# Gather index prefetch for the first ring of layer-0 chunks, the reworked `gather` helper, and the pacing of the injection-buffer zeroing

A Trainium2 kernel in raw Bass, reviewed for correctness before it was run.

## The reference

~~~python
import numpy as np
import jax
import jax.numpy as jnp
def _softmax(x, axis=-1):
    return jax.nn.softmax(x, axis=axis)
def _gelu(x):
    return jax.nn.gelu(x, approximate=True)
def _silu(x):
    return jax.nn.silu(x)
def _sigmoid(x):
    return jax.nn.sigmoid(x)
def _layernorm(x, axis=-1, eps=1e-05):
    m = jnp.mean(x, axis=axis, keepdims=True)
    v = jnp.var(x, axis=axis, keepdims=True)
    return (x - m) / jnp.sqrt(v + eps)
def _scatter_add(tgt, idx, src, axis=0):
    return tgt.at[idx].add(src)
def _segment_sum(src, seg, n):
    return jax.ops.segment_sum(src, seg, n)
kernel_name = 'mk_gnn_resnorm_d2_gnn_r32_dec835'
def setup_inputs(seed: int=0):
    np.random.seed(seed)
    _w = jnp.asarray
    def _rec_inputs():
        import jax
        import jax.numpy as jnp
        _gk = jax.random.key(seed)
        x = -0.000202 + 1 * jax.random.normal(jax.random.fold_in(_gk, 1), (3125, 64), jnp.float32)
        src = jax.random.randint(jax.random.fold_in(_gk, 2), (100000,), 0, 3125, jnp.int32)
        dst = jax.random.randint(jax.random.fold_in(_gk, 3), (100000,), 0, 3125, jnp.int32)
        _o = jnp.argsort(dst, stable=True)
        src = src[_o]
        dst = dst[_o]
        edge_attr_16 = -0.00010739 + 0.99994 * jax.random.normal(jax.random.fold_in(_gk, 12), (100000, 16), jnp.float32)
        edge_attr_32 = -8.62073e-06 + 0.999901 * jax.random.normal(jax.random.fold_in(_gk, 13), (100000, 32), jnp.float32)
        edge_type_3 = jax.random.randint(jax.random.fold_in(_gk, 14), (100000,), 0, 3, jnp.int32)
        node_type_2 = jax.random.randint(jax.random.fold_in(_gk, 15), (3125,), 0, 2, jnp.int32)
        return (x, src, dst, edge_attr_16, edge_attr_32, edge_type_3, node_type_2)
    x, src, dst, edge_attr_16, edge_attr_32, edge_type_3, node_type_2 = _rec_inputs()
    def _L0_gnn_setup():
        import jax, jax.numpy as jnp
        import numpy as np
        N, M = (3125, 25000)
        F_IN, F_E, H = (64, 16, 64)
        T_NODE, T_EDGE = (2, 3)
        HEAD_DIM = 16.0
        def _node_proj(x, W, b, node_type):
            p = jnp.einsum('nf,tfh->tnh', x, W) + b[:, None, :]
            return jnp.take_along_axis(p, node_type[None, :, None], axis=0)[0]
        key = jax.random.key(seed)
        ks = jax.random.split(key, 16)
        inp = {'x': jax.random.normal(ks[0], (N, F_IN), jnp.float32), 'edge_feat': jax.random.normal(ks[1], (M, F_E), jnp.float32), 'node_type': jax.random.randint(ks[2], (N,), 0, T_NODE, jnp.int32), 'edge_src': jax.random.randint(ks[3], (M,), 0, N, jnp.int32), 'edge_dst': jax.random.randint(ks[4], (M,), 0, N, jnp.int32), 'edge_type': jax.random.randint(ks[5], (M,), 0, T_EDGE, jnp.int32)}
        s_n = 1.0 / np.sqrt(F_IN)
        s_e = 1.0 / np.sqrt(F_E)
        for i, name in enumerate(['W1', 'W2', 'W3', 'W4']):
            inp[name] = jax.random.normal(ks[6 + i], (T_NODE, F_IN, H), jnp.float32) * s_n
            inp['b' + name[1]] = jax.random.normal(ks[10 + i], (T_NODE, H), jnp.float32) * 0.01
        inp['W5'] = jax.random.normal(ks[14], (T_EDGE, F_E, H), jnp.float32) * s_e
        inp['b5'] = jax.random.normal(ks[15], (T_EDGE, H), jnp.float32) * 0.01
        return inp
    _L0_gnn_all = _L0_gnn_setup()
    _L0_gnn_in = {k: v for k, v in _L0_gnn_all.items() if k in ('W1', 'b1', 'W2', 'b2', 'W3', 'b3', 'W4', 'b4', 'W5', 'b5')}
    del _L0_gnn_all
    def _L1_gnn_setup():
        import jax, jax.numpy as jnp
        import numpy as np
        N_NODES = 3125
        N_EDGES = 31250
        D_NODE = 64
        D_EDGE = 32
        D_OUT = 64
        EPS = 1e-07
        BETA = 1.0
        key = jax.random.key(seed)
        ks = jax.random.split(key, 6)
        node_feats = jax.random.normal(ks[0], (N_NODES, D_NODE), dtype=jnp.float32)
        edge_feats = jax.random.normal(ks[1], (N_EDGES, D_EDGE), dtype=jnp.float32)
        src = jax.random.randint(ks[2], (N_EDGES,), 0, N_NODES, dtype=jnp.int32)
        dst = jax.random.randint(ks[3], (N_EDGES,), 0, N_NODES, dtype=jnp.int32)
        We = jax.random.normal(ks[4], (D_EDGE, D_OUT), dtype=jnp.float32) / np.sqrt(D_EDGE)
        be = jnp.zeros((D_OUT,), dtype=jnp.float32)
        Wm = jax.random.normal(ks[5], (D_NODE, D_OUT), dtype=jnp.float32) / np.sqrt(D_NODE)
        bm = jnp.zeros((D_OUT,), dtype=jnp.float32)
        return {'node_feats': node_feats, 'edge_feats': edge_feats, 'src': src, 'dst': dst, 'We': We, 'be': be, 'Wm': Wm, 'bm': bm}
    _L1_gnn_all = _L1_gnn_setup()
    _L1_gnn_in = {k: v for k, v in _L1_gnn_all.items() if k in ('We', 'be', 'Wm', 'bm')}
    del _L1_gnn_all
    return {'x': x, 'src': src, 'dst': dst, 'edge_attr_16': edge_attr_16, 'edge_attr_32': edge_attr_32, 'edge_type_3': edge_type_3, 'node_type_2': node_type_2, 'L0_gnn_W1': _L0_gnn_in['W1'], 'L0_gnn_b1': _L0_gnn_in['b1'], 'L0_gnn_W2': _L0_gnn_in['W2'], 'L0_gnn_b2': _L0_gnn_in['b2'], 'L0_gnn_W3': _L0_gnn_in['W3'], 'L0_gnn_b3': _L0_gnn_in['b3'], 'L0_gnn_W4': _L0_gnn_in['W4'], 'L0_gnn_b4': _L0_gnn_in['b4'], 'L0_gnn_W5': _L0_gnn_in['W5'], 'L0_gnn_b5': _L0_gnn_in['b5'], 'L1_gnn_We': _L1_gnn_in['We'], 'L1_gnn_be': _L1_gnn_in['be'], 'L1_gnn_Wm': _L1_gnn_in['Wm'], 'L1_gnn_bm': _L1_gnn_in['bm']}
def reference(x, src, dst, edge_attr_16, edge_attr_32, edge_type_3, node_type_2, L0_gnn_W1, L0_gnn_b1, L0_gnn_W2, L0_gnn_b2, L0_gnn_W3, L0_gnn_b3, L0_gnn_W4, L0_gnn_b4, L0_gnn_W5, L0_gnn_b5, L1_gnn_We, L1_gnn_be, L1_gnn_Wm, L1_gnn_bm):
    import jax
    import jax.numpy as jnp
    def _L0_gnn_ref(x, edge_feat, W1, b1, W2, b2, W3, b3, W4, b4, W5, b5, node_type, edge_src, edge_dst, edge_type):
        import jax, jax.numpy as jnp
        import numpy as np
        N, M = (3125, 25000)
        F_IN, F_E, H = (64, 16, 64)
        T_NODE, T_EDGE = (2, 3)
        HEAD_DIM = 16.0
        def _node_proj(x, W, b, node_type):
            p = jnp.einsum('nf,tfh->tnh', x, W) + b[:, None, :]
            return jnp.take_along_axis(p, node_type[None, :, None], axis=0)[0]
        n = x.shape[0]
        h1 = _node_proj(x, W1, b1, node_type)
        h2 = _node_proj(x, W2, b2, node_type)
        h3 = _node_proj(x, W3, b3, node_type)
        h4 = _node_proj(x, W4, b4, node_type)
        w5e = jnp.einsum('mf,mfh->mh', edge_feat, W5[edge_type]) + b5[edge_type]
        num = jnp.sum(h3[edge_dst] * (h4[edge_src] + w5e), axis=-1)
        score = jax.nn.softmax((num / jnp.sqrt(HEAD_DIM))[:, None], axis=-1)[:, 0]
        msg = score[:, None] * (h2[edge_src] + w5e)
        out = h1 + jax.ops.segment_sum(msg, edge_dst, num_segments=n)
        return out
    def _L1_gnn_ref(node_feats, edge_feats, src, dst, We, be, Wm, bm):
        import jax, jax.numpy as jnp
        import numpy as np
        N_NODES = 3125
        N_EDGES = 31250
        D_NODE = 64
        D_EDGE = 32
        D_OUT = 64
        EPS = 1e-07
        BETA = 1.0
        n = node_feats.shape[0]
        m = node_feats[src] + (edge_feats @ We + be)
        m = jax.nn.relu(m) + EPS
        z = m * BETA
        zmax = jax.ops.segment_max(z, dst, num_segments=n)
        ez = jnp.exp(z - zmax[dst])
        denom = jax.ops.segment_sum(ez, dst, num_segments=n)
        a = ez / denom[dst]
        agg = jax.ops.segment_sum(m * a, dst, num_segments=n)
        feats = node_feats + agg
        return feats @ Wm + bm
    x = _layernorm(x + _L0_gnn_ref(x, edge_attr_16, L0_gnn_W1, L0_gnn_b1, L0_gnn_W2, L0_gnn_b2, L0_gnn_W3, L0_gnn_b3, L0_gnn_W4, L0_gnn_b4, L0_gnn_W5, L0_gnn_b5, node_type_2, src, dst, edge_type_3), axis=-1)
    x = _layernorm(x + _L1_gnn_ref(x, edge_attr_32, src, dst, L1_gnn_We, L1_gnn_be, L1_gnn_Wm, L1_gnn_bm), axis=-1)
    return x
_drawn_inputs = setup_inputs
def setup_inputs(seed=0):
    import zlib
    import numpy as np
    out = dict(_drawn_inputs(seed))
    spreads = {'L1_gnn_be': (0.0, 0.1), 'L1_gnn_bm': (0.0, 0.1)}
    factors = {'L0_gnn_b1': 53.308}
    for name, (base, spread) in spreads.items():
        noise = np.random.default_rng([zlib.crc32(name.encode()), seed]).standard_normal(out[name].shape)
        drawn = base * np.exp(spread * noise) if base else spread * noise
        out[name] = jnp.asarray(drawn.astype(out[name].dtype))
    for name, factor in factors.items():
        out[name] = (out[name] * factor).astype(out[name].dtype)
    return out
~~~

## The kernel before

This version passed the check below.

Parts that the change does not touch are left out, as marked.

~~~python
import concourse.bass as bass
from concourse import mybir
from contextlib import ExitStack
N_NODES = 3125
N_EDGES = 100000
C = 64
F0, F1 = 16, 32
T_EDGE = 3
P = 128
NP = 125
NT = N_NODES // NP
CH = 512
TILES = CH // P
CHUNKS = 2 * -(-N_EDGES // (4 * CH))
HALF = CHUNKS * CH
EP = 2 * HALF
ROW = 256
ROWS = EP // ROW
PER_P = EP // P
CUT_ROW = 2 * (HALF - 1)
DUMP = EP
EPS = 1e-7
LN_EPS = 1e-5
GROUPS = 5
GT = NT // GROUPS
ZEROINGS = 28
ZEROINGS_EARLY = 6
RING = 4
NT_DVE = 12
W_ORDER = ((C, 3 * C), (3 * C, 4 * C), (0, C))
BIG = 1e30
def gnn_program(nc, t, out):
    f32, bf16, i32 = mybir.dt.float32, mybir.dt.bfloat16, mybir.dt.int32
    ALU, ACT, AX = mybir.AluOpType, mybir.ActivationFunctionType, mybir.AxisListType
    ctx = ExitStack()
    with ctx:
        def sb(name, shape, dt=f32):
            return ctx.enter_context(nc.sbuf_tensor(name, shape, dt))
        def pb(name, cols):
            return ctx.enter_context(nc.psum_tensor(name, [P, cols], f32))
        def sem(name):
            return ctx.enter_context(nc.semaphore(name))
        def sems(name):
            return [sem(f"{name}_{s}") for s in range(2)]
        def scratch(name, shape, dt=f32):
            return nc.dram_tensor(name, shape, dt).ap()
        d_keep = scratch("d_keep", [1, EP], bf16)
        d_pen = scratch("d_pen", [1, EP], bf16)
        d_type = scratch("d_type", [1, EP], bf16)
        d_h24 = scratch("d_h24", [N_NODES, 2 * C])
        d_h3 = scratch("d_h3", [N_NODES, C])
        d_inj = scratch("d_inj", [EP + NP * NT, C])
        d_run0 = scratch("d_run0", [EP, C])
        d_x1 = scratch("d_x1", [N_NODES, C])
        d_run1 = scratch("d_run1", [EP, 2 * C])
        d_max = scratch("d_max", [C * HALF, 1])
# ... lines 57 to 71 left out
        H = sb("H", [NP, NT, 4 * C])
        node_i = sb("node_i", [NP, NT], i32)
        node = sb("node", [NP, NT])
        keys = sb("keys", [NP, ROWS], i32)
        full_rows = sb("full_rows", [NP, NT])
        row_i = sb("row_i", [NP, NT], i32)
        block1 = sb("block1", [P, NT * ROW])
        found = block1[0:NP, :].bitcast(i32).rearrange("p (i k) -> p i k", i=NT)
        ntype_i = sb("ntype_i", [C + 1, N_NODES], i32)
        le = [sb(f"le{k}", [NP, ROWS], bf16) for k in range(4)]
        sign = [sb(f"sign{k}", [NP, ROWS], bf16) for k in range(2)]
# ... lines 83 to 87 left out
        last = sb("last", [NP, NT])
        last_i = sb("last_i", [NP, NT], i32)
        tmp_n = sb("tmp_n", [NP, NT])
        first_i = sb("first_i", [NP, NT], i32)
        mid_i = sb("mid_i", [NP, 2], i32)
        mid = sb("mid", [NP, 2])
        mid_same = sb("mid_same", [NP, 1])
        cross = sb("cross", [NP, NT])
        not_cross = sb("not_cross", [NP, NT])
        fix = sb("fix", [16, C])
        mb_col = sb("mb_col", [NP, 1])
        lane_i = sb("lane_i", [C, 1], i32)
        lane = sb("lane", [C, 1])
        mb_i = sb("mb_i", [C, 1], i32)
        max_ab = sb("max_ab", [C, 2])
        max_ab_wide = sb("max_ab_wide", [C, 2, NP])
        dst_i = sb("dst_i", [P, PER_P], i32)
        prev_i = sb("prev_i", [P, PER_P], i32)
        type_i = sb("type_i", [P, PER_P], i32)
        dst_step = sb("dst_step", [P, PER_P])
        keep_r = sb("keep_r", [P, PER_P], bf16)
        pen_r = sb("pen_r", [P, PER_P], bf16)
        type_r = sb("type_r", [P, PER_P], bf16)
        idx = [sb(f"idx{s}", [P, 2 * TILES], i32) for s in range(2)]
        rows0 = [sb(f"rows0_{s}", [P, TILES, 2, 2 * C]) for s in range(2)]
        rows1 = [r[:, :, :, :].rearrange("p j h c -> p (j h c)")[:, 0:TILES * 2 * C].rearrange("p (j h c) -> p j h c", j=TILES, h=2)
                 for r in rows0]
        rows0 += [block1[:, k * 4 * CH // 2:(k + 1) * 4 * CH // 2].rearrange("p (j h c) -> p j h c", j=TILES, h=2) for k in range(RING - 2)]
        types = [sb(f"types{s}", [P, CH], bf16) for s in range(2)]
        feat = [sb(f"feat{s}", [P, CH]) for s in range(2)]
        featm = [sb(f"featm{s}", [P, CH]) for s in range(2)]
        keep = [sb(f"keep{s}", [P, CH], bf16) for s in range(2)]
        inj = [sb(f"inj{s}", [P, TILES, 2 * C]) for s in range(2)]
        keep_late = [sb(f"keep_late{s}", [P, CH], bf16) for s in range(2)]
        h3d = [sb(f"h3d{s}", [P, CH]) for s in range(2)]
        prod = [sb(f"prod{s}", [P, CH]) for s in range(2)]
        q2_sb = [sb(f"q2_sb{s}", [P, CH]) for s in range(2)]
        prob_wide = [sb(f"prob_wide{s}", [P, TILES, 2, C]) for s in range(2)]
        msg = [sb(f"msg{s}", [P, CH]) for s in range(2)]
        run = [sb(f"run{s}", [P, CH]) for s in range(2)]
        score, diff, expo, prob = ([sb(f"{n}{s}", [P, TILES, 2, 1]) for s in range(2)] for n in ("score", "diff", "expo", "prob"))
        top, total, inv = ([sb(f"{n}{s}", [P, TILES, 2]) for s in range(2)] for n in ("top", "total", "inv"))
        stage0 = [sb(f"stage0_{s}", [P, TILES, 2 * C]) for s in range(2)]
# ... lines 131 to 155 left out
        featsT = [sb(f"featsT{s}", [C + 1, NP]) for s in range(2)]
        wide = [pb(f"wide{s}", 2 * CH) for s in range(2)]
        bank = [pb(f"bank{b}", CH) for b in range(4)]
        q2 = [w[:, 0:CH] for w in wide]
        q4 = [w[:, CH:2 * CH] for w in wide]
        p_inj, p_num, p_prob, p_out0 = bank
        p_m, p_out1 = bank[0:2], wide
        s_const, s_nodes, s_edges = sem("s_const"), sem("s_nodes"), sem("s_edges")
        s_wzero, s_weights, s_ones = sem("s_wzero"), sem("s_weights"), sem("s_ones")
        s_keys, s_iota, s_zeros = sem("s_keys"), sem("s_iota"), sem("s_zeros")
        s_half, s_signs = sem("s_half"), sem("s_signs")
        s_w31 = sem("s_w31")
        s_typed, s_proj, s_sel = sem("s_typed"), sem("s_proj"), sem("s_sel")
        s_h24, s_h3, s_rowlists, s_lists = sem("s_h24"), sem("s_h3"), sem("s_rowlists"), sem("s_lists")
        s_row_i, s_found, s_end, s_shift = sem("s_row_i"), [sem(f"s_found_{g}") for g in range(GROUPS)], sem("s_end"), sem("s_shift")
        s_first_i, s_last_i, s_injzero, s_inj = sem("s_first_i"), sem("s_last_i"), sem("s_injzero"), sem("s_inj")
        s_fix, s_fixed, s_mbcol, s_mbps, s_mb_i = sem("s_fix"), sem("s_fixed"), sem("s_mbcol"), sem("s_mbps"), sem("s_mb_i")
        s_vec = sem("s_vec")
        s_chunks = sem("s_chunks")
        idx_in, got_rows, feat_in, keep_in, inj_in = sems("idx_in"), sems("got_rows"), sems("feat_in"), sems("keep_in"), sems("inj_in")
        masked, q4_ready, q2_ready, injT = sems("masked"), sems("q4_ready"), sems("q2_ready"), sems("injT")
        keep_copied, q2_copied, h3_ready, prod_ready = sems("keep_copied"), sems("q2_copied"), sems("h3_ready"), sems("prod_ready")
        num_ready, score_ready, diff_ready = sems("num_ready"), sems("score_ready"), sems("diff_ready")
        exps_ready, prob_ready = sems("exps_ready"), sems("prob_ready")
        softmax_step = sems("softmax_step")
        wide_ready, probT, msg_ready = sems("wide_ready"), sems("probT"), sems("msg_ready")
        run_ready, runT, staged, stored = sems("run_ready"), sems("runT"), sems("staged"), sems("stored")
        s_cut0, s_square, s_squared, s_var, s_sqrt, s_x1, s_x1_out = (sem("s_cut0"), sem("s_square"), sem("s_squared"),
                                                                      sem("s_var"), sem("s_sqrt"), sem("s_x1"), sem("s_x1_out"))
        s_got = [sem(f"s_got_{g}") for g in range(GROUPS)]
        idx1_in, got1_rows, feat1_in, pen_in = sems("idx1_in"), sems("got1_rows"), sems("feat1_in"), sems("pen_in")
        z_ready, relu_ready, m_ready = sems("z_ready"), sems("relu_ready"), sems("m_ready")
        max_ready = sems("max_ready")
        shift_ready, y_ready = sems("shift_ready"), sems("y_ready")
        updown_ready, decay_ready, expm_ready = sems("updown_ready"), sems("decay_ready"), sems("expm_ready")
        mexp_ready, s_run, n_run, run1T, staged1, stored1, max_out = (sems("mexp_ready"), sems("s_run"), sems("n_run"),
                                                                     sems("run1T"), sems("staged1"), sems("stored1"), sems("max_out"))
        s_ones1 = sem("s_ones1")
        s_cut1, s_mb, s_maxwide, s_maxps, s_dmx, s_wgt = (sem("s_cut1"), sem("s_mb"), sem("s_maxwide"),
                                                                  sem("s_maxps"), sem("s_dmx"), sem("s_wgt"))
        s_feats, s_fT, s_fTsb, s_y, s_fin, s_out = (sem("s_feats"), sem("s_fT"), sem("s_fTsb"), sem("s_y"),
                                                       sem("s_fin"), sem("s_out"))
        block = ctx.enter_context(nc.Block())
        PEELED = 4
        def steps(eng, step, before, after, first=PEELED, unroll=2):
# ... lines 201 to 208 left out
            for c in range(stop, CHUNKS + after):
                step(lambda d: peeled(c + d))
        def wait(eng, semaphore, count):
            if not (isinstance(count, int) and count == 0):
                eng.wait_ge(semaphore, count)
        @block.sync
        def _(sp):
            sp.dma_start(keys[:, :], t["keys"].to_broadcast([NP, ROWS])).then_inc(s_keys, 16)
            sp.dma_start(ntype_i[:, :], t["node_type"].to_broadcast([C + 1, N_NODES])).then_inc(s_nodes, 16)
            sp.dma_start(xT[0:C], t["xT"]).then_inc(s_nodes, 16)
            for name, a, b, landed in (("24", C, 3 * C, s_nodes), ("3", 3 * C, 4 * C, s_w31), ("1", 0, C, s_w31)):
                sp.dma_start(w_nodes[0:C, :, a:b], t["W" + name].rearrange("t f h -> f t h")).then_inc(landed, 16)
                sp.dma_start(w_nodes[C:C + 1, :, a:b], t["b" + name].rearrange("(a t) h -> a t h", a=1)).then_inc(landed, 16)
            sp.dma_start(mid_i[:, :], t["mid"].to_broadcast([NP, 2])).then_inc(s_w31, 16)
            sp.dma_start(dst_i[:, :], t["dst"].rearrange("a b -> (a b)").rearrange("(p k) -> p k", p=P)).then_inc(s_edges, 16)
            sp.dma_start(prev_i[:, :], t["dst_prev"]).then_inc(s_edges, 16)
            sp.dma_start(type_i[:, :], t["etype"]).then_inc(s_edges, 16)
# ... lines 226 to 229 left out
            def offsets(c):
                return sp.snap(c * P), sp.snap(c * (2 * CH)), [sp.snap(c * CH), sp.snap(c * CH + HALF)]
            def load_src(s, r, of_src, used_up, landed):
                wait(sp, used_up[s], 16 * 2 * TILES * r)
                sp.dma_start(idx[s][:, :], t["src"][bass.ds(of_src, P), :]).then_inc(landed[s], 16)
            def load_features0(s, r, of_edge):
                wait(sp, masked[s], r)
                for h in range(2):
                    sp.dma_start(types[s][h * C:(h + 1) * C, :],
                                 d_type[:, bass.ds(of_edge[h], CH)].to_broadcast([C, CH])).then_inc(feat_in[s], 16)
                    sp.dma_start(feat[s][h * C:h * C + T_EDGE * F0, :],
                                 t["ea16x3T"][:, bass.ds(of_edge[h], CH)]).then_inc(feat_in[s], 16)
            def load_keep(s, r, of_edge):
                wait(sp, keep_copied[s], r)
                wait(sp, h3_ready[s], r)
                for h in range(2):
                    sp.dma_start(keep[s][h * C:(h + 1) * C, :],
                                 d_keep[:, bass.ds(of_edge[h], CH)].to_broadcast([C, CH])).then_inc(keep_in[s], 16)
            def load_inj(s, r, of_inj):
                wait(sp, injT[s], r)
                sp.dma_start(inj[s][:, :, :], d_inj[bass.ds(of_inj, 2 * CH), :]
                             .rearrange("(p j h) c -> p j (h c)", j=TILES, h=2)).then_inc(inj_in[s], 16)
            for s in range(2):
                load_src(s, 0, s * P, got_rows, idx_in)
            sp.wait_ge(s_wzero, 2)
            for h in range(2):
                b = h * C
                sp.dma_start(w5[b:b + T_EDGE * F0, b:b + C], t["W5"].rearrange("t f h -> (t f) h")).then_inc(s_weights, 16)
                sp.dma_start(w5[b + T_EDGE * F0:b + T_EDGE * (F0 + 1), b:b + C], t["b5"]).then_inc(s_weights, 16)
            sp.wait_ge(s_rowlists, 3)
            for dst, src in ((d_keep, keep_r), (d_pen, pen_r), (d_type, type_r)):
                sp.dma_start(dst.rearrange("a (p b) -> (a p) b", p=P), src[:, :]).then_inc(s_lists, 16)
            for h in range(2):
                b = h * C
                sp.dma_start(we[b:b + F1, b:b + C], t["We"]).then_inc(s_weights, 16)
                sp.dma_start(we[b + F1:b + F1 + 1, b:b + C], t["be"]).then_inc(s_weights, 16)
            sp.dma_start(wm[0:C, :], t["Wm"]).then_inc(s_weights, 16)
            sp.dma_start(wm[C:C + 1, :], t["bm"]).then_inc(s_weights, 16)
            sp.wait_ge(s_lists, 48)
            sp.wait_ge(s_ones, 5)
            for s in range(2):
                load_features0(s, 0, [s * CH, s * CH + HALF])
                load_keep(s, 0, [s * CH, s * CH + HALF])
            sp.wait_ge(s_sel, 2 * NT)
            sp.dma_start(d_h3.rearrange("(p i) c -> p i c", i=NT), H[:, :, 3 * C:4 * C]).then_inc(s_h3, 16)
            sp.wait_ge(s_end, 1)
            sp.dma_start(start[1:NP, 0:1], end[0:NP - 1, NT - 1:NT]).then_inc(s_shift, 16)
            for c in range(2, 6):
                load_src(c % 2, c // 2, c * P, got_rows, idx_in)
            for s in range(2):
                load_features0(s, 1, [(2 + s) * CH, (2 + s) * CH + HALF])
            sp.wait_ge(s_fix, 16)
            sp.wait_ge(s_inj, 16 * NT)
            sp.dma_start(d_inj[1:2, :], fix[0:1, :]).then_inc(s_fixed, 16)
            sp.wait_ge(s_fixed, 16)
            for s in range(2):
                load_inj(s, 0, s * (2 * CH))
            for s in range(2):
                load_inj(s, 1, (2 + s) * (2 * CH))
                load_keep(s, 1, [(2 + s) * CH, (2 + s) * CH + HALF])
            with sp.Fori(2, CHUNKS // 2 - 1) as i:
                for s in range(2):
                    of_src, of_inj, of_edge = offsets(2 * i + s)
                    load_features0(s, i, of_edge)
                    load_inj(s, i, of_inj)
                    load_keep(s, i, of_edge)
                    load_src(s, i + 1, sp.snap(of_src + 2 * P), got_rows, idx_in)
            for c in range(CHUNKS - 2, CHUNKS):
                load_features0(c % 2, c // 2, [c * CH, c * CH + HALF])
# ... lines 299 to 303 left out
            def load_features1(s, r, of_edge):
                wait(sp, z_ready[s], r)
                for h in range(2):
                    sp.dma_start(feat[s][h * C:h * C + F1, :],
                                 t["ea32T"][:, bass.ds(of_edge[h], CH)]).then_inc(feat1_in[s], 16)
            def load_pen(s, r, of_edge):
                sp.wait_ge(s_lists, 48)
                wait(sp, shift_ready[s], r)
                for h in range(2):
                    sp.dma_start(keep[s][h * C:(h + 1) * C, :],
                                 d_pen[:, bass.ds(of_edge[h], CH)].to_broadcast([C, CH])).then_inc(pen_in[s], 16)
            sp.wait_ge(s_ones1, 1)
            for s in range(2):
                sp.wait_ge(got_rows[s], 16 * 2 * TILES * (CHUNKS // 2))
                sp.dma_start(idx[s][:, :], t["src"][s * P:(s + 1) * P, :]).then_inc(idx1_in[s], 16)
                load_features1(s, 0, [s * CH, s * CH + HALF])
                load_pen(s, 0, [s * CH, s * CH + HALF])
            for g in range(GROUPS):
                sp.wait_ge(s_x1, g + 1)
                sp.dma_start(d_x1.rearrange("(p i) c -> p i c", i=NT)[:, g * GT:(g + 1) * GT, :],
                             x1[:, g * GT:(g + 1) * GT, :]).then_inc(s_x1_out, 16)
            with sp.Fori(1, CHUNKS // 2) as i:
                for s in range(2):
                    of_src, _, of_edge = offsets(2 * i + s)
                    load_src(s, i, of_src, got1_rows, idx1_in)
                    load_features1(s, i, of_edge)
                    load_pen(s, i, of_edge)
# ... lines 331 to 334 left out
                sp.wait_ge(s_fin, g + 1)
                sp.dma_start(out.rearrange("(p i) c -> p i c", i=NT)[:, g * GT:(g + 1) * GT, :],
                             x1[:, g * GT:(g + 1) * GT, :]).then_inc(s_out, 16)
            sp.wait_ge(s_out, 16 * GROUPS)
        @block.gpsimd
        def _(pool):
            pool.iota(node_i[:, :], pattern=[[1, NT]], base=0, channel_multiplier=NT).then_inc(s_iota, 1)
            pool.iota(lane_i[:, :], pattern=[[0, 1]], base=0, channel_multiplier=HALF).then_inc(s_iota, 1)
            pool.memset(w5[:, :], 0.0).then_inc(s_wzero, 1)
            pool.memset(we[:, :], 0.0).then_inc(s_wzero, 1)
            for s in range(2):
                pool.memset(featsT[s][:, :], 1.0).then_inc(s_ones, 1)
                pool.memset(feat[s][:, :], 1.0).then_inc(s_ones, 1)
            pool.memset(ones[:, :], 1.0).then_inc(s_ones, 1)
            pool.wait_ge(s_row_i, 1)
            for i in range(NT):
                pool.indirect_dma_start(out=found[:, i, :], out_offset=None, in_=t["dst"],
                                        in_offset=bass.IndirectOffsetOnAxis(ap=row_i[:, i:i + 1], axis=0)).then_inc(s_found[i // GT], 16)
            def gather(s, r, begun, landed_idx, used_up, uses, dst, table, landed):
                pool.wait_ge(landed_idx[s], 16 * (r + 1))
                wait(pool, used_up[s], uses)
                pool.sem_inc(begun, 1)
                for j in range(2 * TILES):
                    pool.indirect_dma_start(out=dst[:, j % TILES, j // TILES, :], out_offset=None, in_=table,
                                            in_offset=bass.IndirectOffsetOnAxis(ap=idx[s][:, j:j + 1], axis=0)).then_inc(landed[s], 16)
            pool.wait_ge(s_h24, 16 * GROUPS)
            pool.wait_ge(s_end, 1)
            for c in range(RING):
                gather(c % 2, c // 2, s_chunks, idx_in, q2_ready, 0, rows0[c], d_h24, got_rows)
            pool.wait_ge(s_h3, 16)
            pool.indirect_dma_start(out=fix[:, :], out_offset=None, in_=d_h3,
                                    in_offset=bass.IndirectOffsetOnAxis(ap=mid_i[0:16, 1:2], axis=0)).then_inc(s_fix, 16)
            pool.wait_ge(s_injzero, 16 * ZEROINGS)
            pool.wait_ge(s_first_i, 1)
            for i in range(NT):
                pool.indirect_dma_start(out=d_inj, out_offset=bass.IndirectOffsetOnAxis(ap=first_i[:, i:i + 1], axis=0),
                                        in_=H[:, i, 3 * C:4 * C], in_offset=None).then_inc(s_inj, 16)
            with pool.Fori(1, CHUNKS // RING) as i:
                for k in range(RING):
                    r = RING // 2 * i + k // 2
                    gather(k % 2, r, s_chunks, idx_in, q2_ready, r - RING // 2 + 1, rows0[k], d_h24, got_rows)
            for c in range(CHUNKS - CHUNKS % RING, CHUNKS):
                gather(c % 2, c // 2, s_chunks, idx_in, q2_ready, c // 2 - RING // 2 + 1, rows0[c % RING], d_h24, got_rows)
            pool.wait_ge(s_last_i, 1)
            for s in range(2):
                pool.wait_ge(stored[s], 16 * (CHUNKS // 2))
            for i in range(NT):
                pool.indirect_dma_start(out=got0[:, i, :], out_offset=None, in_=d_run0,
                                        in_offset=bass.IndirectOffsetOnAxis(ap=last_i[:, i:i + 1], axis=0)).then_inc(s_got[i // GT], 16)
            pool.wait_ge(s_x1_out, 16 * GROUPS)
            for s in range(2):
                gather(s, 0, s_chunks, idx1_in, z_ready, 0, rows1[s], d_x1, got1_rows)
            with pool.Fori(1, CHUNKS // 2) as i:
                for s in range(2):
                    gather(s, i, s_chunks, idx1_in, z_ready, i, rows1[s], d_x1, got1_rows)
            pool.wait_ge(s_mb_i, 1)
            for s in range(2):
                pool.wait_ge(max_out[s], 16 * (CHUNKS // 2))
            pool.indirect_dma_start(out=max_ab[:, 1:2], out_offset=None, in_=d_max,
                                    in_offset=bass.IndirectOffsetOnAxis(ap=mb_i[:, 0:1], axis=0)).then_inc(s_mb, 16)
            for s in range(2):
                pool.wait_ge(stored1[s], 16 * (CHUNKS // 2))
            for i in range(NT):
                pool.indirect_dma_start(out=H[:, i, 0:2 * C], out_offset=None, in_=d_run1,
                                        in_offset=bass.IndirectOffsetOnAxis(ap=last_i[:, i:i + 1], axis=0)).then_inc(s_got[i // GT], 16)
        @block.scalar
        def _(act):
            zeroed = d_inj[0:EP, :].rearrange("(z p r) c -> z p (r c)", z=ZEROINGS, p=P)
            def zero_rows(z):
                act.dma_start(zeroed[z], zeros[:, :]).then_inc(s_injzero, 16)
            act.wait_ge(s_half, 1)
            act.wait_ge(s_keys, 16)
            for n, i in enumerate(range(NT_DVE, NT)):
                if n >= 2:
                    act.wait_ge(s_signs, n - 1)
                act.activation(sign[n % 2][:, :], keys[:, :], ACT.Sign, bias=node_half[:, i:i + 1],
                               accum_out=full_rows[:, i:i + 1]).then_inc(s_signs, 1)
            act.wait_ge(s_nodes, 16 * 4)
            act.wait_ge(s_zeros, 1)
            for z in range(ZEROINGS_EARLY):
                zero_rows(z)
            for n in range(3 * NT):
                i, (a, b) = n % NT, W_ORDER[n // NT]
                act.wait_ge(s_proj, n + 1)
                act.activation(H[:, i, a:b], bank[n % 2][0:NP, 0:b - a], ACT.Copy).then_inc(s_sel, 1)
                if n < NT and i % GT == GT - 1:
                    act.wait_ge(s_sel, n + 1)
                    act.dma_start(d_h24.rearrange("(p i) c -> p i c", i=NT)[:, i + 1 - GT:i + 1, :],
                                  H[:, i + 1 - GT:i + 1, C:3 * C]).then_inc(s_h24, 16)
                if n % 3 == 0 and n < 3 * (ZEROINGS - ZEROINGS_EARLY):
                    zero_rows(ZEROINGS_EARLY + n // 3)
            def exponents(s, r, c):
                act.wait_ge(diff_ready[s], r + 1)
                act.activation(expo[s][:, :, :, :], diff[s][:, :, :, :], ACT.Exp).then_inc(exps_ready[s], 1)
            def widen(s, r, c):
                act.wait_ge(prob_ready[s], r + 1)
                wait(act, probT[s], r)
                act.activation(prob_wide[s][:, :, :, :], prob[s][:, :, :, :].to_broadcast([P, TILES, 2, C]),
                               ACT.Copy).then_inc(wide_ready[s], 1)
            def copies(s, r, c):
                act.wait_ge(keep_in[s], 32 * (r + 1))
                wait(act, run_ready[s], r)
                act.activation(keep_late[s][:, :], keep[s][:, :], ACT.Copy).then_inc(keep_copied[s], 1)
                act.wait_ge(q2_ready[s], r + 1)
                wait(act, msg_ready[s], r)
                act.activation(q2_sb[s][:, :], q2[s], ACT.Copy).then_inc(q2_copied[s], 1)
            def store0(s, r, c):
                act.wait_ge(runT[s], r + 1)
                wait(act, stored[s], 16 * r)
                act.activation(stage0[s][:, :, :].rearrange("p j c -> p (j c)"), p_out0[:, :], ACT.Copy).then_inc(staged[s], 1)
                act.wait_ge(staged[s], r + 1)
                act.dma_start(d_run0[bass.ds(2 * CH * c, 2 * CH), :].rearrange("(p j h) c -> p j (h c)", j=TILES, h=2),
                              stage0[s][:, :, :]).then_inc(stored[s], 16)
            def step0(chunk):
# ... lines 449 to 459 left out
            def messages(s, r, c):
                act.wait_ge(z_ready[s], r + 1)
                act.activation(relu[s][:, :], p_m[s][:, :], ACT.Relu).then_inc(relu_ready[s], 1)
                act.wait_ge(relu_ready[s], r + 1)
                wait(act, mexp_ready[s], r)
                act.activation(m[s][:, :], relu[s][:, :], ACT.Copy, bias=EPS).then_inc(m_ready[s], 1)
            def decays(s, r, c):
                act.wait_ge(y_ready[s], r + 1)
                act.activation(up[s], y[s][:, :], ACT.Relu).then_inc(updown_ready[s], 1)
                act.activation(down[s][:, :], y[s][:, :], ACT.Relu, scale=-1.0).then_inc(updown_ready[s], 1)
                wait(act, n_run[s], r)
                act.wait_ge(updown_ready[s], 2 * r + 2)
                act.activation(expm[s][:, :], down[s][:, :], ACT.Exp, scale=-1.0).then_inc(expm_ready[s], 1)
                act.activation(decay[s][:, :], up[s], ACT.Exp, scale=-1.0).then_inc(decay_ready[s], 1)
            def store_max(s, r, c):
                act.dma_start(d_max.rearrange("(c e) a -> c (e a)", c=C)[:, bass.ds(c * CH, CH)],
                              runmax[s][C:P, 1:CH + 1]).then_inc(max_out[s], 16)
            def store1(s, r, c):
                act.wait_ge(run1T[s], r + 1)
                wait(act, stored1[s], 16 * r)
                turned = p_out1[s][:, :].rearrange("p (j q h c) -> p j q h c", j=TILES, q=2, h=2)
                for q in range(2):
                    act.activation(stage1[s][:, :, :, q, :], turned[:, :, q], ACT.Copy).then_inc(staged1[s], 1)
                act.wait_ge(staged1[s], 2 * r + 2)
                act.dma_start(d_run1[bass.ds(2 * CH * c, 2 * CH), :].rearrange("(p j h) c -> p (j h c)", j=TILES, h=2),
                              stage1[s][:, :, :, :, :].rearrange("p j h q c -> p (j h q c)")).then_inc(stored1[s], 16)
            def step1(chunk):
# ... lines 487 to 500 left out
        def _(pe):
# ... lines 502 to 519 left out
            def project0(slot, r, c):
                s = slot % 2
                pe.wait_ge(masked[s], r + 1)
                wait(pe, prod_ready[s], r)
                pe.matmul(q4[s], w5[:, :], featm[s][:, :], start=True, stop=True)
                pe.wait_ge(got_rows[s], 16 * 2 * TILES * (r + 1))
                rows = [rows0[slot][:, j, :, :].rearrange("p h c -> p (h c)") for j in range(TILES)]
                for j in range(TILES):
                    ins = pe.matmul(q4[s][:, j:CH:TILES], rows[j][:, 1:4 * C:2], ident[:, :], is_transpose=True,
                                    start=False, stop=True, skip_group_check=True)
                ins.then_inc(q4_ready[s], 1)
                wait(pe, q2_copied[s], r)
                pe.matmul(q2[s], w5[:, :], featm[s][:, :], start=True, stop=True)
                for j in range(TILES):
                    ins = pe.matmul(q2[s][:, j:CH:TILES], rows[j][:, 0:4 * C:2], ident[:, :], is_transpose=True,
                                    start=False, stop=True, skip_group_check=True)
                ins.then_inc(q2_ready[s], 1)
            def inject(s, r, c):
                pe.wait_ge(inj_in[s], 16 * (r + 1))
                if isinstance(c, int) and c == 0:
                    pe.wait_ge(s_sel, 3 * NT)
                else:
# ... lines 542 to 578 left out
            def project1(s, r, c):
                pe.wait_ge(feat1_in[s], 32 * (r + 1))
                wait(pe, relu_ready[s], r)
                pe.matmul(p_m[s][:, :], we[:, :], feat[s][:, :], start=True, stop=True)
                pe.wait_ge(got1_rows[s], 16 * 2 * TILES * (r + 1))
                for j in range(TILES):
                    ins = pe.matmul(p_m[s][:, j:CH:TILES], rows1[s][:, j, :, :].rearrange("p h c -> p (h c)"), ident[:, :],
                                    is_transpose=True, start=False, stop=True, skip_group_check=True)
                ins.then_inc(z_ready[s], 1)
            def turn1(s, r, c):
                pe.wait_ge(n_run[s], r + 1)
                wait(pe, staged1[s], 2 * r)
                for j in range(TILES):
                    for q, src in enumerate((run_s[s], run_n[s])):
# ... lines 593 to 620 left out
        def _(dve):
            linked = [0]
            def then(ins):
                linked[0] += 1
                ins.then_inc(s_vec, 1)
                dve.wait_ge(s_vec, linked[0])
            def nodes_of(ap):
                return ap.unsqueeze(2).to_broadcast([NP, ap.shape[1], C])
            def channels_of(ap, tiles=NT):
                return ap.unsqueeze(1).to_broadcast([NP, tiles, C])
            def edge_row(edge):
# ... lines 632 to 693 left out
            def score_parts(s, r, c):
# ... lines 695 to 699 left out
                dve.wait_ge(softmax_step[s], 3 * r + 1)
                wait(dve, exps_ready[s], r)
                dve.tensor_tensor(diff[s][:, :, :, :], score[s][:, :, :, :], top[s][:, :, :].unsqueeze(3), ALU.subtract).then_inc(diff_ready[s], 1)
            def mask(s, r, c):
                dve.wait_ge(feat_in[s], 16 * 4 * (r + 1))
                wait(dve, q2_ready[s], r)
                dve.scalar_tensor_tensor(featm[s][:, :], types[s][:, :], type_of_row[:, :], feat[s][:, :],
                                         ALU.is_equal, ALU.mult).then_inc(masked[s], 1)
            def products(s, r, c):
# ... lines 709 to 715 left out
                dve.wait_ge(q4_ready[s], r + 1)
                wait(dve, num_ready[s], r)
                dve.tensor_tensor(prod[s][:, :], h3d[s][:, :], q4[s], ALU.mult).then_inc(prod_ready[s], 1)
            def probabilities(s, r, c):
# ... lines 720 to 723 left out
                dve.wait_ge(softmax_step[s], 3 * r + 3)
                wait(dve, wide_ready[s], r)
                dve.tensor_tensor(prob[s][:, :, :, :], expo[s][:, :, :, :], inv[s][:, :, :].unsqueeze(3), ALU.mult).then_inc(prob_ready[s], 1)
            def message_sums(s, r, c):
# ... lines 728 to 732 left out
                if not (isinstance(c, int) and c == 0):
                    dve.wait_ge(run_ready[1 - s], r + s)
                wait(dve, runT[s], r)
                dve.tensor_tensor_scan(run[s][:, :], keep_late[s][:, :], msg[s][:, :], run[1 - s][:, CH - 1:CH],
                                       ALU.mult, ALU.add).then_inc(run_ready[s], 1)
# ... lines 738 to 741 left out
            steps(dve, step0, 1, 2)
            def layer_norm(src, g, first):
                at = slice(g * GT, (g + 1) * GT)
                then(dve.tensor_reduce(mean[:, at], src, AX.X, ALU.add))
                then(dve.tensor_scalar(mean[:, at], mean[:, at], 1.0 / C, None, ALU.mult))
                dve.tensor_tensor(centred[:, at, :], src, nodes_of(mean[:, at]), ALU.subtract).then_inc(s_square, 1)
                dve.wait_ge(s_squared, first + g + 1)
                then(dve.tensor_reduce(var[:, at], sq[:, at, :], AX.X, ALU.add))
# ... lines 750 to 771 left out
            def maxima(s, r, c):
                first = isinstance(c, int) and c == 0
                wait(dve, max_out[s], 16 * r)
                if not first:
                    dve.wait_ge(max_ready[1 - s], 2 * (r + s))
# ... lines 777 to 781 left out
                dve.wait_ge(max_ready[s], 2 * r + 2)
                wait(dve, updown_ready[s], 2 * r)
                dve.tensor_tensor(y[s][:, :], runmax[s][:, 0:CH], keep[s][:, :], ALU.add).then_inc(shift_ready[s], 1)
                dve.wait_ge(shift_ready[s], r + 1)
                dve.tensor_tensor(y[s][:, :], m[s][:, :], y[s][:, :], ALU.subtract).then_inc(y_ready[s], 1)
            def sums(s, r, c):
# ... lines 788 to 790 left out
                dve.wait_ge(decay_ready[s], r + 1)
                wait(dve, run1T[s], r)
                if not first:
                    dve.wait_ge(s_run[1 - s], r + s)
# ... lines 795 to 838 left out
def kernel(x, src, dst, edge_attr_16, edge_attr_32, edge_type_3, node_type_2,
# ... lines 840 to 875 left out
    for name, a in arrays.items():
        a = np.ascontiguousarray(a)
        feed[f"in_{name}"] = a
        aps[name] = nc.dram_tensor(f"in_{name}", a.shape, mybir.dt.from_np(a.dtype), kind="ExternalInput").ap()
    out = nc.dram_tensor("out", (N_NODES, C), mybir.dt.float32, kind="ExternalOutput").ap()
# ... lines 881 to 883 left out
~~~

## The change

The source indices of the first four layer-0 chunks are loaded by one early DMA into a new tile `idx_first`. GpSimd can then issue all four ring gathers once `d_h24` is stored and `s_end` is reached, without a round trip through the sync engine for each index reload. The two `idx` tiles start at chunks 4 and 5, and `gather` now takes its index tile, load count and semaphores directly. The later zeroing DMAs of `d_inj` move behind the first projection pass, so that they do not compete with the stores of `d_h24`.

~~~diff
--- before.py
+++ after.py
@@ -108,8 +108,9 @@
         keep_r = sb("keep_r", [P, PER_P], bf16)
         pen_r = sb("pen_r", [P, PER_P], bf16)
         type_r = sb("type_r", [P, PER_P], bf16)
         idx = [sb(f"idx{s}", [P, 2 * TILES], i32) for s in range(2)]
+        idx_first = sb("idx_first", [P, RING, 2 * TILES], i32)
         rows0 = [sb(f"rows0_{s}", [P, TILES, 2, 2 * C]) for s in range(2)]
         rows1 = [r[:, :, :, :].rearrange("p j h c -> p (j h c)")[:, 0:TILES * 2 * C].rearrange("p (j h c) -> p j h c", j=TILES, h=2)
                  for r in rows0]
         rows0 += [block1[:, k * 4 * CH // 2:(k + 1) * 4 * CH // 2].rearrange("p (j h c) -> p j h c", j=TILES, h=2) for k in range(RING - 2)]
@@ -170,8 +171,9 @@
         s_row_i, s_found, s_end, s_shift = sem("s_row_i"), [sem(f"s_found_{g}") for g in range(GROUPS)], sem("s_end"), sem("s_shift")
         s_first_i, s_last_i, s_injzero, s_inj = sem("s_first_i"), sem("s_last_i"), sem("s_injzero"), sem("s_inj")
         s_fix, s_fixed, s_mbcol, s_mbps, s_mb_i = sem("s_fix"), sem("s_fixed"), sem("s_mbcol"), sem("s_mbps"), sem("s_mb_i")
         s_vec = sem("s_vec")
+        s_idx_first = sem("s_idx_first")
         s_chunks = sem("s_chunks")
         idx_in, got_rows, feat_in, keep_in, inj_in = sems("idx_in"), sems("got_rows"), sems("feat_in"), sems("keep_in"), sems("inj_in")
         masked, q4_ready, q2_ready, injT = sems("masked"), sems("q4_ready"), sems("q2_ready"), sems("injT")
         keep_copied, q2_copied, h3_ready, prod_ready = sems("keep_copied"), sems("q2_copied"), sems("h3_ready"), sems("prod_ready")
@@ -248,10 +250,11 @@
             def load_inj(s, r, of_inj):
                 wait(sp, injT[s], r)
                 sp.dma_start(inj[s][:, :, :], d_inj[bass.ds(of_inj, 2 * CH), :]
                              .rearrange("(p j h) c -> p j (h c)", j=TILES, h=2)).then_inc(inj_in[s], 16)
-            for s in range(2):
-                load_src(s, 0, s * P, got_rows, idx_in)
+            sp.dma_start(idx_first[:, :, :], t["src"][0:RING * P, :].rearrange("(c p) k -> p c k", p=P)).then_inc(s_idx_first, 16)
+            for s in range(2):
+                sp.dma_start(idx[s][:, :], t["src"][(RING + s) * P:(RING + s + 1) * P, :]).then_inc(idx_in[s], 16)
             sp.wait_ge(s_wzero, 2)
             for h in range(2):
                 b = h * C
                 sp.dma_start(w5[b:b + T_EDGE * F0, b:b + C], t["W5"].rearrange("t f h -> (t f) h")).then_inc(s_weights, 16)
@@ -273,10 +276,8 @@
             sp.wait_ge(s_sel, 2 * NT)
             sp.dma_start(d_h3.rearrange("(p i) c -> p i c", i=NT), H[:, :, 3 * C:4 * C]).then_inc(s_h3, 16)
             sp.wait_ge(s_end, 1)
             sp.dma_start(start[1:NP, 0:1], end[0:NP - 1, NT - 1:NT]).then_inc(s_shift, 16)
-            for c in range(2, 6):
-                load_src(c % 2, c // 2, c * P, got_rows, idx_in)
             for s in range(2):
                 load_features0(s, 1, [(2 + s) * CH, (2 + s) * CH + HALF])
             sp.wait_ge(s_fix, 16)
             sp.wait_ge(s_inj, 16 * NT)
@@ -349,19 +350,19 @@
             pool.wait_ge(s_row_i, 1)
             for i in range(NT):
                 pool.indirect_dma_start(out=found[:, i, :], out_offset=None, in_=t["dst"],
                                         in_offset=bass.IndirectOffsetOnAxis(ap=row_i[:, i:i + 1], axis=0)).then_inc(s_found[i // GT], 16)
-            def gather(s, r, begun, landed_idx, used_up, uses, dst, table, landed):
-                pool.wait_ge(landed_idx[s], 16 * (r + 1))
-                wait(pool, used_up[s], uses)
-                pool.sem_inc(begun, 1)
+            def gather(src, landed_idx, loads, used_up, uses, dst, table, landed):
+                pool.wait_ge(landed_idx, 16 * loads)
+                wait(pool, used_up, uses)
+                pool.sem_inc(s_chunks, 1)
                 for j in range(2 * TILES):
                     pool.indirect_dma_start(out=dst[:, j % TILES, j // TILES, :], out_offset=None, in_=table,
-                                            in_offset=bass.IndirectOffsetOnAxis(ap=idx[s][:, j:j + 1], axis=0)).then_inc(landed[s], 16)
+                                            in_offset=bass.IndirectOffsetOnAxis(ap=src[:, j:j + 1], axis=0)).then_inc(landed, 16)
             pool.wait_ge(s_h24, 16 * GROUPS)
             pool.wait_ge(s_end, 1)
             for c in range(RING):
-                gather(c % 2, c // 2, s_chunks, idx_in, q2_ready, 0, rows0[c], d_h24, got_rows)
+                gather(idx_first[:, c, :], s_idx_first, 1, q2_ready[c % 2], 0, rows0[c], d_h24, got_rows[c % 2])
             pool.wait_ge(s_h3, 16)
             pool.indirect_dma_start(out=fix[:, :], out_offset=None, in_=d_h3,
                                     in_offset=bass.IndirectOffsetOnAxis(ap=mid_i[0:16, 1:2], axis=0)).then_inc(s_fix, 16)
             pool.wait_ge(s_injzero, 16 * ZEROINGS)
@@ -370,24 +371,25 @@
                 pool.indirect_dma_start(out=d_inj, out_offset=bass.IndirectOffsetOnAxis(ap=first_i[:, i:i + 1], axis=0),
                                         in_=H[:, i, 3 * C:4 * C], in_offset=None).then_inc(s_inj, 16)
             with pool.Fori(1, CHUNKS // RING) as i:
                 for k in range(RING):
-                    r = RING // 2 * i + k // 2
-                    gather(k % 2, r, s_chunks, idx_in, q2_ready, r - RING // 2 + 1, rows0[k], d_h24, got_rows)
+                    r = RING // 2 * i + k // 2 - RING // 2 + 1
+                    gather(idx[k % 2], idx_in[k % 2], r, q2_ready[k % 2], r, rows0[k], d_h24, got_rows[k % 2])
             for c in range(CHUNKS - CHUNKS % RING, CHUNKS):
-                gather(c % 2, c // 2, s_chunks, idx_in, q2_ready, c // 2 - RING // 2 + 1, rows0[c % RING], d_h24, got_rows)
+                r = c // 2 - RING // 2 + 1
+                gather(idx[c % 2], idx_in[c % 2], r, q2_ready[c % 2], r, rows0[c % RING], d_h24, got_rows[c % 2])
             pool.wait_ge(s_last_i, 1)
             for s in range(2):
                 pool.wait_ge(stored[s], 16 * (CHUNKS // 2))
             for i in range(NT):
                 pool.indirect_dma_start(out=got0[:, i, :], out_offset=None, in_=d_run0,
                                         in_offset=bass.IndirectOffsetOnAxis(ap=last_i[:, i:i + 1], axis=0)).then_inc(s_got[i // GT], 16)
             pool.wait_ge(s_x1_out, 16 * GROUPS)
             for s in range(2):
-                gather(s, 0, s_chunks, idx1_in, z_ready, 0, rows1[s], d_x1, got1_rows)
+                gather(idx[s], idx1_in[s], 1, z_ready[s], 0, rows1[s], d_x1, got1_rows[s])
             with pool.Fori(1, CHUNKS // 2) as i:
                 for s in range(2):
-                    gather(s, i, s_chunks, idx1_in, z_ready, i, rows1[s], d_x1, got1_rows)
+                    gather(idx[s], idx1_in[s], i + 1, z_ready[s], i, rows1[s], d_x1, got1_rows[s])
             pool.wait_ge(s_mb_i, 1)
             for s in range(2):
                 pool.wait_ge(max_out[s], 16 * (CHUNKS // 2))
             pool.indirect_dma_start(out=max_ab[:, 1:2], out_offset=None, in_=d_max,
@@ -420,10 +422,10 @@
                 if n < NT and i % GT == GT - 1:
                     act.wait_ge(s_sel, n + 1)
                     act.dma_start(d_h24.rearrange("(p i) c -> p i c", i=NT)[:, i + 1 - GT:i + 1, :],
                                   H[:, i + 1 - GT:i + 1, C:3 * C]).then_inc(s_h24, 16)
-                if n % 3 == 0 and n < 3 * (ZEROINGS - ZEROINGS_EARLY):
-                    zero_rows(ZEROINGS_EARLY + n // 3)
+                if n >= NT and (n - NT) % 2 == 0 and ZEROINGS_EARLY + (n - NT) // 2 < ZEROINGS:
+                    zero_rows(ZEROINGS_EARLY + (n - NT) // 2)
             def exponents(s, r, c):
                 act.wait_ge(diff_ready[s], r + 1)
                 act.activation(expo[s][:, :, :, :], diff[s][:, :, :, :], ACT.Exp).then_inc(exps_ready[s], 1)
             def widen(s, r, c):
~~~

## The check

The check is the build for the chip, then a run in the instruction-level simulator with its race detector on. The run must end, and the outputs must be finite and agree with the reference within bounds. The ways it can end:

A. it passes
B. a data race: two accesses to the same memory (SBUF, PSUM or DRAM) that nothing orders, a PSUM bank conflict among them
C. a semaphore race: a wait that different increments can meet, or an increment or clear that is not ordered with a wait and can change what the wait sees
D. deadlock or hang: instructions wait on each other for ever, whether the build finds the cycle, the simulator stops, or the run times out
E. NaN or inf turns up in an output or on the way
F. wrong values: finite, but they differ from the reference by more than the check allows
G. a read of memory that was never written or still holds another tile's data, or an access out of bounds
H. the build refuses the kernel: no space, an operand or instruction that the hardware rules do not allow, or a check of the builder such as low-precision accumulation
I. the chip stops the program with an error

## The review, before the run

**Sizes.** `CHUNKS` is 98 and `RING` is 4. Each gather issues 8 indirect DMAs, so it adds 128 to `got_rows[s]`.

**Index loads, safe.** `idx_first` has one writer, and each of its four gathers waits for `s_idx_first` at 16. `idx[s]` first receives chunk 4+s.
- The sync loop then loads chunk 2i+s+2 for i = 2..47, which is chunks 6 to 97.
- Chunk c is load number c//2 - 1. The pool loop computes `r = RING // 2 * i + k // 2 - RING // 2 + 1`, which gives 1 for chunk 4. The tail gives 47 for chunk 96, matching 1 + 46 loads.
- The reload of chunk 6+s waits for `got_rows[s]` at 384, so chunk 4+s has finished with `idx[s]`.
- Layer 1 keeps its counts: `idx1_in` at 1, then i+1.

**Row slots, slot release safe.** Chunk c reuses `rows0[c % 4]` after `q2_ready[s]` reaches c//2 - 1, as before. `rows0[2]` and `rows0[3]` lie in `block1`, and `s_end` still guards them against `found`.

**Zeroing, safe.** The new condition fires at n = 25, 27, ..., 67. That is 22 DMAs on top of the 6 early ones, so `s_injzero` reaches 16 * 28. ACT waits on nothing new, so no cycle appears.

**Space, shapes and semaphores.** `idx_first` costs 128 bytes per partition. The rearrange `"(c p) k -> p c k"` matches four blocks of 128 rows. About 155 semaphores are in use.

**`got_rows`, least trusted.** It has one semaphore per parity. PE reads it with `pe.wait_ge(got_rows[s], 16 * 2 * TILES * (r + 1))`, which is 128 for chunk 0 and 256 for chunk 2. That threshold means "chunk 0 has landed" only if chunk 2's DMAs cannot add to the count first.

Before the change that held indirectly. `load_src` for chunk 2 waited for `got_rows[0]` at 128, and the gather of chunk 2 waited for that load through `idx_in`. Only one gather per parity was ever in flight.

After the change, the loop `for c in range(RING)` waits only for `s_idx_first`. `uses` is 0, so `wait(pool, used_up, uses)` emits nothing. The gathers of chunks 0 and 2 are issued with no completion wait between them, and both add to `got_rows[0]`. Sixteen DMAs can supply 256 increments while PE waits for 128. For example, partial completions of chunk 2's DMAs can make up what chunk 0's DMAs still lack of 128 and meet the wait while one part of `rows0[0]` is still unwritten. Chunks 1 and 3 do the same on `got_rows[1]`.

The next pair is open too. Chunk 4 waits for `idx_in[0]` at 16, which comes early, and `q2_ready[0]` at 1, which says only that PE consumed chunk 0. Nothing on Pool waits for chunk 2's gather, so chunks 2 and 4 can mix under the 256 threshold. From chunk 6 on, the sync wait at 384 restores the discipline.

Issue from one queue does not close this. The Trainium skill's page "DMA: Bandwidth & Descriptors" says that two in-flight DMAs sharing a semaphore can meet a threshold with the later one's partial completions, and asks for one semaphore per in-flight slot. The kernel follows that rule elsewhere. `s_found` and `s_got` are split per group, while `s_inj`, `s_lists` and `s_h24` are waited on only at their totals.

**Which report comes first.** The unsafe read of `rows0[0]` is a consequence. The direct fault is a wait that increments of different gathers can satisfy. Values in the simulator could still be right.

**Numerics** are unchanged.

Chances: A 9%, B 8%, C 75%, D 2%, E 1%, F 1%, G 2%, H 2%, I 0%.

Forecast: C

## The result

The version failed with a semaphore race.

~~~text
SemaphoreRace: PE (I-2005) waits for semaphore $141 got_rows_0 >= 128, which can be met by Pool (I-450) (incremented it to 16), Pool (I-453) (incremented it to 32), Pool (I-456) (incremented it to 48), Pool (I-459) (incremented it to 64), Pool (I-462) (incremented it to 80), Pool (I-465) (incremented it to 96), Pool (I-468) (incremented it to 112), Pool (I-471) (incremented it to 128) and also by Pool (I-502) (incremented it to 144), Pool (I-505) (incremented it to 160), Pool (I-508) (incremented it to 176), Pool (I-511) (incremented it to 192), Pool (I-514) (incremented it to 208), Pool (I-517) (incremented it to 224), Pool (I-520) (incremented it to 240), Pool (I-523) (incremented it to 256): on hardware the wait may pass after either.
~~~

## The repair

A later version passed the same check. Against the failing version:

~~~diff
--- before.py
+++ after.py
@@ -345,56 +345,58 @@
             pool.memset(we[:, :], 0.0).then_inc(s_wzero, 1)
             for s in range(2):
                 pool.memset(featsT[s][:, :], 1.0).then_inc(s_ones, 1)
                 pool.memset(feat[s][:, :], 1.0).then_inc(s_ones, 1)
             pool.memset(ones[:, :], 1.0).then_inc(s_ones, 1)
             pool.wait_ge(s_row_i, 1)
             for i in range(NT):
                 pool.indirect_dma_start(out=found[:, i, :], out_offset=None, in_=t["dst"],
                                         in_offset=bass.IndirectOffsetOnAxis(ap=row_i[:, i:i + 1], axis=0)).then_inc(s_found[i // GT], 16)
-            def gather(src, landed_idx, loads, used_up, uses, dst, table, landed):
+            def gather(src, landed_idx, loads, used_up, uses, dst, table, landed, before):
+                wait(pool, landed, 16 * 2 * TILES * before)
                 pool.wait_ge(landed_idx, 16 * loads)
                 wait(pool, used_up, uses)
                 pool.sem_inc(s_chunks, 1)
                 for j in range(2 * TILES):
                     pool.indirect_dma_start(out=dst[:, j % TILES, j // TILES, :], out_offset=None, in_=table,
                                             in_offset=bass.IndirectOffsetOnAxis(ap=src[:, j:j + 1], axis=0)).then_inc(landed, 16)
             pool.wait_ge(s_h24, 16 * GROUPS)
             pool.wait_ge(s_end, 1)
             for c in range(RING):
-                gather(idx_first[:, c, :], s_idx_first, 1, q2_ready[c % 2], 0, rows0[c], d_h24, got_rows[c % 2])
+                gather(idx_first[:, c, :], s_idx_first, 1, q2_ready[c % 2], 0, rows0[c], d_h24, got_rows[c % 2], c // 2)
             pool.wait_ge(s_h3, 16)
             pool.indirect_dma_start(out=fix[:, :], out_offset=None, in_=d_h3,
                                     in_offset=bass.IndirectOffsetOnAxis(ap=mid_i[0:16, 1:2], axis=0)).then_inc(s_fix, 16)
             pool.wait_ge(s_injzero, 16 * ZEROINGS)
             pool.wait_ge(s_first_i, 1)
             for i in range(NT):
                 pool.indirect_dma_start(out=d_inj, out_offset=bass.IndirectOffsetOnAxis(ap=first_i[:, i:i + 1], axis=0),
                                         in_=H[:, i, 3 * C:4 * C], in_offset=None).then_inc(s_inj, 16)
             with pool.Fori(1, CHUNKS // RING) as i:
                 for k in range(RING):
-                    r = RING // 2 * i + k // 2 - RING // 2 + 1
-                    gather(idx[k % 2], idx_in[k % 2], r, q2_ready[k % 2], r, rows0[k], d_h24, got_rows[k % 2])
+                    r = RING // 2 * i + k // 2
+                    loads = uses = r - RING // 2 + 1
+                    gather(idx[k % 2], idx_in[k % 2], loads, q2_ready[k % 2], uses, rows0[k], d_h24, got_rows[k % 2], r)
             for c in range(CHUNKS - CHUNKS % RING, CHUNKS):
-                r = c // 2 - RING // 2 + 1
-                gather(idx[c % 2], idx_in[c % 2], r, q2_ready[c % 2], r, rows0[c % RING], d_h24, got_rows[c % 2])
+                loads = uses = c // 2 - RING // 2 + 1
+                gather(idx[c % 2], idx_in[c % 2], loads, q2_ready[c % 2], uses, rows0[c % RING], d_h24, got_rows[c % 2], c // 2)
             pool.wait_ge(s_last_i, 1)
             for s in range(2):
                 pool.wait_ge(stored[s], 16 * (CHUNKS // 2))
             for i in range(NT):
                 pool.indirect_dma_start(out=got0[:, i, :], out_offset=None, in_=d_run0,
                                         in_offset=bass.IndirectOffsetOnAxis(ap=last_i[:, i:i + 1], axis=0)).then_inc(s_got[i // GT], 16)
             pool.wait_ge(s_x1_out, 16 * GROUPS)
             for s in range(2):
-                gather(idx[s], idx1_in[s], 1, z_ready[s], 0, rows1[s], d_x1, got1_rows[s])
+                gather(idx[s], idx1_in[s], 1, z_ready[s], 0, rows1[s], d_x1, got1_rows[s], 0)
             with pool.Fori(1, CHUNKS // 2) as i:
                 for s in range(2):
-                    gather(idx[s], idx1_in[s], i + 1, z_ready[s], i, rows1[s], d_x1, got1_rows[s])
+                    gather(idx[s], idx1_in[s], i + 1, z_ready[s], i, rows1[s], d_x1, got1_rows[s], i)
             pool.wait_ge(s_mb_i, 1)
             for s in range(2):
                 pool.wait_ge(max_out[s], 16 * (CHUNKS // 2))
             pool.indirect_dma_start(out=max_ab[:, 1:2], out_offset=None, in_=d_max,
                                     in_offset=bass.IndirectOffsetOnAxis(ap=mb_i[:, 0:1], axis=0)).then_inc(s_mb, 16)
             for s in range(2):
                 pool.wait_ge(stored1[s], 16 * (CHUNKS // 2))
             for i in range(NT):
                 pool.indirect_dma_start(out=H[:, i, 0:2 * C], out_offset=None, in_=d_run1,
~~~

## Why

**The fault.** `got_rows[s]` is one counter per parity, and each gather adds 8 × 16 = 128 to it. In `project0`, PE waits `pe.wait_ge(got_rows[s], 16 * 2 * TILES * (r + 1))`, which is 128 for chunk 0. That number identifies chunk 0 only if chunk 2's increments cannot arrive before chunk 0 is complete.

**What kept them apart before.** `load_src` reloads `idx[0]` for chunk 2 behind `wait(sp, used_up[s], 16 * 2 * TILES * r)`, which is `got_rows[0]` at 128. Chunk 2's gather then waited for that load through `idx_in[0]` at 32. The guard on index-tile reuse therefore also kept one gather in flight per counter.

**What the change removed.** The first four chunks take their indices from `idx_first`, each behind the same wait, for `s_idx_first` at 16. The call `gather(idx_first[:, c, :], s_idx_first, 1, q2_ready[c % 2], 0, rows0[c], d_h24, got_rows[c % 2])` passes `uses` = 0, so `wait` emits nothing for `used_up`. The sync loop `for c in range(2, 6):` is gone. Pool issues chunks 0 and 2 with no completion wait between them.

**The message.** In `project0`, only chunk 0 on `got_rows_0` has a threshold of 128. The increments to 16 through 128 are the first eight DMAs on that counter in Pool order, which are chunk 0's. Those to 144 through 256 are the next eight, which are chunk 2's. All sixteen can be in flight while PE waits, so completions from both can add up to 128.

**The repair.** The line `wait(pool, landed, 16 * 2 * TILES * before)` makes Pool hold each gather until every earlier gather on the same counter has landed.
- For chunk 2, `before` is `c // 2` = 1, so Pool waits for 128. PE's threshold can then be met only by chunk 0.
- For chunks 4 and 5, `before` is `r` = 2, so Pool waits for 256. This closes the overlap of chunks 2 and 4 (and of 3 and 5): `idx_in` at 16 and `q2_ready` at 1 did not cover it.

This is a cure, because the order is real on the engine that issues the DMAs. Chunks of opposite parity may still overlap, since they use different counters.

**Lines that add no needed order.**
- From chunk 6 on, the sync engine's wait for `got_rows[s]` at 384 and above already orders the gathers through `idx_in`.
- In layer 1, `z_ready[s]` at i already follows PE's wait for `got1_rows[s]` at 128 * i.
- `loads = uses = ...` only renames the old `r`, freeing `r` for the new argument.

**Lines of the change that are not at fault.** The repair leaves alone the repaced `zero_rows`, the `idx_first` load and the early load of chunks 4 and 5 into `idx`. The repaired version passes with all of them in place.

**Not settled.** The message names only `got_rows_0` at 128. The same overlap on `got_rows_1`, and that of chunks 2 and 4, follow from the code and were not reported separately. A repair with the new wait only on chunks 2 to 5 should suffice by the argument above (not run). No run shows whether the values would have come out wrong.

## On a chip

Yes, it can do harm: PE could pass the wait at 128 on a mix of completions and transpose parts of `rows0[0]` that have not landed, giving wrong chunk values. This rests on the Trainium skill's page "DMA: Bandwidth & Descriptors", which reports stale data on trn2 when two in-flight DMAs share a semaphore; this kernel was not run on a chip.

## The review in hindsight

The review was right in cause and letter. The deciding step was to ask what had made the old threshold unambiguous: "`load_src` for chunk 2 waited for `got_rows[0]` at 128, and the gather of chunk 2 waited for that load through `idx_in`". It then noticed that the new ring loop waits only for `s_idx_first` and that a `uses` of 0 emits no wait.

The count "Sixteen DMAs can supply 256 increments while PE waits for 128" matches the two groups of eight in the message. The tool reported that same wait, for chunk 0 on `got_rows_0`.

It also followed the hazard one step further, to chunks 2 and 4 under the 256 threshold. The repair covers that pair as well, by passing `r` as `before` in the loop. Its statement that "the sync wait at 384 restores the discipline" from chunk 6 agrees with the repair's wait being redundant there.

Its example counts whole DMAs, while the page it cites speaks of the later DMA's partial completions.

## What to carry to other kernels

When a change gives a prefetch its own buffer, list every order that the old buffer's reuse wait provided, including the one that kept transfers on a shared completion semaphore apart. For each threshold wait on a DMA semaphore, check that no transfer later than the ones its threshold counts can be issued on that semaphore before those have landed. If one can, make the issuing engine wait for the earlier total first, as this repair does, or use one semaphore per in-flight slot, as the Trainium skill's page "DMA: Bandwidth & Descriptors" advises.
